# Transformer layer: attention, then top-2 gated feed-forward with layer norms

A Trainium2 kernel in raw Bass, and a series of changes to it. Each change is traced through the code, then its result is given.

The kernel queues instructions for five engines on `Line` objects; `sig` and `dma` return a mark, which is a semaphore and a count, and `wait` queues a wait unless `seen` shows that the line has already waited that far. After normalisation, QKV and attention, the feed-forward part runs eight blocks of 512 tokens with 40 weight steps each: 16 up-projection steps, four `fc1` steps and two times ten down-projection steps. In these steps each product is split by `mm3` into three matmuls of high and low halves, with weights passing through a `ring` of three slots. PSUM banks 0 to 3 take the up-projection and the first column half, and banks 4 to 7 take `top2`, `fc1` and the second half. `tail` normalises the block, adds the residual and stores it, queued through `later` during the next block, or after the loop for the last block.

## The inputs

The reference program's inputs, by name, type and shape:

~~~text
L0_attn_x: float32 [2, 2048, 1024]
L0_attn_Wqkv: float32 [1024, 768]
L0_attn_bqkv: float32 [768]
L0_attn_Wo: float32 [256, 1024]
L0_attn_bo: float32 [1024]
L0_ffn_gate_w: float32 [1024, 8]
L0_ffn_up_w: float32 [1024, 2048]
L0_ffn_down_w: float32 [2048, 1024]
L0_ffn_fc1_w: float32 [1024, 512]
L0_ffn_fc2_w: float32 [512, 1024]
L0_ffn_expert_w: float32 [512, 512]
L0_ffn_ln_gamma: float32 [1024]
L0_ffn_ln_beta: float32 [1024]
~~~

## The kernel

This version passes the check below. Parts that the changes do not touch are left out, as marked.

~~~python
from contextlib import ExitStack
import concourse.bass as bass
from concourse import mybir
ALU = mybir.AluOpType
ACT = mybir.ActivationFunctionType
AX = mybir.AxisListType
F32 = mybir.dt.float32
F32R = mybir.dt.float32r
I32 = mybir.dt.int32
H = 1024
S = 2048
NB = 2
T = NB * S
KJ = 8
EPS = 1e-5
BASE = 1152
KB = 1024
class Count:
    def __init__(self, sem):
        self.sem, self.n = sem, 0
class Line:
    def __init__(self, count):
        self.count, self.items, self.seen = count, [], {}
    def wait(self, *marks):
        for m in marks:
            if m is not None and self.seen.get(id(m[0]), 0) < m[1]:
                self.seen[id(m[0])] = m[1]
                self.items.append((None, m[0].sem, m[1]))
    def do(self, fn, *args, **kw):
        self.items.append((fn, args, kw, None, 0))
    def sig(self, fn, *args, **kw):
        self.count.n += 1
        self.items.append((fn, args, kw, self.count.sem, 1))
        return self.count, self.count.n
    def dma(self, fn, count, out, in_):
        count.n += 16
        self.items.append((fn, (out, in_), {}, count.sem, 16))
        return count, count.n
    def emit(self, eng):
        for it in self.items:
            if it[0] is None:
                eng.wait_ge(it[1], it[2])
            else:
                ins = it[0](*it[1], **it[2])
                if it[3] is not None:
                    ins.then_inc(it[3], it[4])
class Later:
    def __init__(self):
        self.gens = []
    def add(self, gen):
        self.gens.append(gen)
    def tick(self, n=1):
        while n and self.gens:
            n -= 1
            try:
                next(self.gens[0])
            except StopIteration:
                self.gens.pop(0)
                n += 1
    def drain(self):
        while self.gens:
            self.tick()
def layer(nc, x, wqkv, bqkv, wo, bo, gate, upw, fc1, down, expt, fc2, gamma, beta, ident_c, quad_c,
          x1d, x2d, qd, kd, vd, e2d, out):
    ctx = ExitStack()
    with ctx:
        def count(name):
            return Count(ctx.enter_context(nc.semaphore(name)))
        used = []
        def sb(name, shape, kb, dt=F32):
            used.append(name)
            return nc.alloc_sbuf_tensor_at(name, shape, dt, offset=BASE + int(kb * KB))
        pe, act, dve, pool = (Line(count(n)) for n in ("c_pe", "c_act", "c_dve", "c_pool"))
        sp = Line(None)
        V, A, G, E, D = nc.vector, nc.scalar, nc.gpsimd, nc.tensor, nc.sync.dma_start
        ps = ctx.enter_context(nc.psum_tensor("ps", [128, 8, 512], F32))
# ... lines 77 to 120 left out
        XI = [sb("xi0", [128, 16, 256], 192), sb("xi1", [128, 16, 256], 172)]
        XT = [sb("xt0", [128, 512], 208), sb("xt1", [128, 512], 210), sb("xt2", [128, 512], 168),
# ... lines 123 to 175 left out
        c_out = [count(f"d_out{i}") for i in range(4)]
        def mm3(o, ah, al, bh, bl, first, last, fin=False):
            pe.do(E.matmul, o, ah, bh, start=first, stop=False)
            pe.do(E.matmul, o, ah, bl, start=False, stop=False)
            if fin:
                return pe.sig(E.matmul, o, al, bh, start=False, stop=last)
            pe.do(E.matmul, o, al, bh, start=False, stop=last)
        def split(hi, lo, src, ready, low=None):
            act.wait(*ready)
            m = act.sig(A.copy, hi, src)
            line, eng = low or (dve, V)
            line.wait(m)
            return line.sig(eng.tensor_tensor, lo, src, hi.bitcast(F32), ALU.subtract)
        def rsqrt(v, y, t, ready, done):
            dve.wait(ready)
            m = dve.sig(V.tensor_scalar, t.bitcast(I32), v.bitcast(I32), 1, None, ALU.logical_shift_right)
            yield
            dve.wait(m)
            m = dve.sig(V.tensor_scalar, y.bitcast(I32), t.bitcast(I32), -1, 0x5F3759DF, ALU.mult, ALU.add)
            yield
            for _ in range(3):
                dve.wait(m)
                m = dve.sig(V.tensor_tensor, t, y, y, ALU.mult)
                yield
                dve.wait(m)
                m = dve.sig(V.scalar_tensor_tensor, t, t, -0.5, v, ALU.mult, ALU.mult)
                yield
                dve.wait(m)
                m = dve.sig(V.scalar_tensor_tensor, y, t, 1.5, y, ALU.add, ALU.mult)
                yield
            done.append(m)
        later = Later()
        m_xi = [None, None]
        m_xi_free = [None, None]
        def load_xi(slot, src, *ready, g0=0, g1=16, done=None):
            sp.wait(m_xi_free[slot], *ready)
            for i in range(4):
                m_xi[slot] = sp.dma(D, done or c_xi[slot], XI[slot][32 * i:32 * i + 32, g0:g1, :],
                                    src[32 * g0:32 * g1, 256 * i:256 * i + 256].rearrange("(g b) h -> b g h", b=32))
        st_free = [None] * 5
        st_n = [0]
        def stage_load(stages, src, *ready, cols=1024):
            s = st_n[0] % len(stages)
            st_n[0] += 1
            sp.wait(st_free[s], *ready)
            return s, stages[s], sp.dma(D, c_st[s], stages[s][:, 0:cols], src)
        m_et, m_f2 = [None] * 4, [[] for _ in range(4)]
        def load_et(k, low):
            s, t, m = stage_load(stageA, expt[k // 2, :, 512 * (k % 2):512 * (k % 2) + 512], cols=512)
            st_free[s] = m_et[k] = split(eth[:, k, :], etl[:, k, :], t[:, 0:512], [m], low)
        def load_f2(k, low, lo=0, hi=1024):
            s, t, m = stage_load(stageA, fc2[k, :, lo:hi], cols=hi - lo)
            st_free[s] = split(f2h[:, k, lo:hi], f2l[:, k, lo:hi], t[:, 0:hi - lo], [m], low)
            m_f2[k].append(st_free[s])
# ... lines 230 to 233 left out
        def stats1(c, g0, g1):
            dve.wait(m_xi[c % 2])
            m = None
            for g in range(g0, g1):
                m = dve.sig(V.bn_stats, st1[:, g, :], XI[c % 2][:, g, :])
            return m
        def aggr1(m, g0, g1):
            dve.wait(m)
            for g in range(g0, g1):
                m = dve.sig(V.bn_aggr, mv1[:, g, :], st1[:, g, :])
            return m
        def combine1a(m):
            pe.wait(m, m_cst, m_bank.get(6))
            return pe.sig(E.matmul, ps[:, 6, 0:32], quad[:, :], mv1[:, :, :].rearrange("p a b -> p (a b)"),
                          start=True, stop=True)
        def diff1(c, m):
            dve.wait(m)
            pv = ps[:, 6, 0:32].rearrange("p (a b) -> p a b", b=2)
            dve.wait(m_norm.get(c - 1))
            m1 = dve.sig(V.tensor_scalar, nmean1[:, :], pv[:, :, 0], -1.0, None, ALU.mult)
            m2 = dve.sig(V.tensor_scalar, var1[:, :], pv[:, :, 1], EPS, None, ALU.add)
            dve.wait(m1)
            m1 = dve.sig(V.tensor_tensor, dm1[:, :], mv1[:, :, 0], nmean1[:, :], ALU.add)
            dve.wait(m1)
            return dve.sig(V.tensor_tensor, dm1[:, :], dm1[:, :], dm1[:, :], ALU.mult), m2
        def combine1b(m):
            pe.wait(m)
            return pe.sig(E.matmul, ps[:, 6, 32:48], quad[:, :], dm1[:, :], start=True, stop=True)
        m_comb = []
        def rstd1(m, m2, done):
            dve.wait(m, m2)
            m = dve.sig(V.tensor_tensor, var1[:, :], var1[:, :], ps[:, 6, 32:48], ALU.add)
            m_comb.append(m)
            yield from rsqrt(var1[:, :], rst1[:, :], tmp1[:, :], m, done)
        def norm1(c, g0, g1, ready):
            pool.wait(ready)
            for g in range(g0, g1):
                xg = XI[c % 2][:, g, :]
                m_norm[c] = pool.sig(G.tensor_scalar, xg, xg, nmean1[:, g:g + 1], rst1[:, g:g + 1],
                                     ALU.add, ALU.mult)
        m_xt_free = [None] * 6
        def turn(slot, j, n, *ready):
            dve.wait(*ready, m_xt_free[n])
            m = dve.sig(V.transpose, XT[n][:, :].rearrange("p (g b) -> p g b", b=32), XI[slot][:, :, 32 * j:32 * j + 32])
            if j == 7:
                m_xi_free[slot] = m
            return m
        def slab(n, j, hi, lo, m_turn, hold, low):
            m_xt_free[n] = split(hi[:, j, :], lo[:, j, :], XT[n][:, :], [m_turn, hold], low)
            return m_xt_free[n]
        m_turn = {}
        def turn1(c, j):
            m_turn[c, j] = turn(c % 2, j, j % 4, m_norm[c], m_norm0 if c == 0 else None)
        def slab1(c, j):
            low = (pool, G) if c or j else (dve, V)
            m_slab[c, j] = slab(j % 4, j, xh, xl, m_turn[c, j], m_pe_slab.get((c - 1, j)), low)
# ... lines 290 to 293 left out
        m_b = []
        def e2_part(k, lt, hh):
            rws, cls = slice(128 * lt, 128 * lt + 128), slice(512 * hh, 512 * hh + 512)
            m_e2end[lt, hh] = mm3(ps[:, e2_bank[lt, hh], :], eth[:, k, rws], etl[:, k, rws], f2h[:, k, cls],
                                  f2l[:, k, cls], k == 0, k == 3, fin=k == 3)
        def e2_step(k, between=None):
            pe.wait(m_et[k], *m_f2[k])
            for lt in range(4):
                for hh in range(2):
                    if (lt, hh) != (3, 1):
                        e2_part(k, lt, hh)
                if lt == 0 and between:
                    m_b.append(between())
        def e2_evac(lt):
            for hh in range(2):
                bank = e2_bank[lt, hh]
                act.wait(m_e2end[lt, hh])
                m_bank[bank] = act.sig(A.copy, e2s[lt][:, 512 * hh:512 * hh + 512], ps[:, bank, :])
        def e2_store(lt):
            act.wait(m_bank[e2_bank[lt, 0]], m_bank[e2_bank[lt, 1]])
            for hh in range(2):
                m = act.dma(A.dma_start, c_e2, e2d[hh, lt // 2, :, lt % 2, :], e2s[lt][:, 512 * hh:512 * hh + 512])
            m_e2s.append(m)
# ... lines 317 to 349 left out
        def load_w(part, half, low):
            s, t, m = stage_load(stageA, wqkv[2 * part + half])
            cols = slice(256 * part, 256 * part + 256)
            hi, lo = (w[:, 4 * half:4 * half + 4, cols] for w in (wh, wl))
            src = t[:, :].rearrange("p (a b) -> p a b", a=4)
            act.wait(m)
            ma = act.sig(A.copy, hi, src)
            def rest():
                line, eng = low
                line.wait(ma)
                st_free[s] = m_w[part, half] = line.sig(eng.tensor_tensor, lo, src, hi.bitcast(F32), ALU.subtract)
            return rest
# ... lines 362 to 375 left out
        for g in range(16):
            xg = XI[0][:, g, :]
            line, eng = on_pool if g in (1, 3, 5, 7, 9, 11, 13) else on_dve
            line.wait(done[0])
            mn = line.sig(eng.tensor_scalar, xg, xg, nmean1[:, g:g + 1], rst1[:, g:g + 1], ALU.add, ALU.mult)
            if line is pool:
# ... lines 382 to 415 left out
        def qload(C, *ready):
            qc = 8 * order[C // 8] + C % 8
            sp.wait(m_qdone[qc], *ready)
            m_q[C] = sp.dma(D, c_q[C % 2], qs[C % 2][:, :, :, :].rearrange("p l d c -> p (l d c)").bitcast(F32),
                            qd[qc].rearrange("p l d c -> p (l d c)"))
# ... lines 421 to 438 left out
        def tok(g):
            return 2048 * order[g // 16] + 128 * (g % 16)
        def xload(C):
            for i in range(2):
                g = 2 * C + i
                sp.wait(m_stt.get(g - 2))
                if C == 0:
                    sp.wait(m_qsp, m_xi_free[1], m_xt_free[2], m_xt_free[3])
                m_xload[g] = sp.dma(D, c_x[i], xt[i][:, :], xf[tok(g):tok(g) + 128, :])
        def xadd(C, line=pool, eng=G):
            for i in range(2):
                g = 2 * C + i
                line.wait(m_xload[g], m_bob)
                m_xb[g] = line.sig(eng.tensor_tensor, xt[i][:, :], xt[i][:, :], bob[:, :], ALU.add)
        def x1x2(C):
            k = C % 2 if C < 11 else 0
            return x1s[k], x2s[k], k
        def last_x1x2(C, marks, i):
            c = [c for c in range(C) if x1x2(c)[2] == x1x2(C)[2]]
            return marks[2 * c[-1] + i] if c else None
        def ln2(C):
            x1t, x2t, k = x1x2(C)
            dve.wait(m_st2[1], m_st2[0])
            for i in range(2):
# ... lines 463 to 466 left out
                yield
            dve.wait(m, m_x2w.get(2 * C - 1))
            dve.sig(V.tensor_scalar, nm2[:, 0:2], mv2[:, :, 0], -1.0, None, ALU.mult)
            yield
# ... lines 471 to 474 left out
            for i in range(2):
                g = 2 * C + i
                pool.wait(done[0], m_stt[g], last_x1x2(C, m_x2st, i))
                m_x2w[g] = pool.sig(G.tensor_scalar, x2t[i][:, :], x1t[i][:, :], nm2[:, i:i + 1], rst2[:, i:i + 1],
                                    ALU.add, ALU.mult)
# ... lines 480 to 483 left out
        def s_unit(g, kb):
            C, i = divmod(g, 2)
            if kb == 0:
                pe.wait(m_q[C])
            pe.wait(m_kt[kb], m_sfree.get((g - 1, kb)))
            q, cols = qs[C % 2], slice(128 * i, 128 * i + 128)
            for d in range(2):
                m = mm3(ps[:, kb, :], q[:, 0, d, cols], q[:, 1, d, cols], kT[0][:, kb, d, :], kT[1][:, kb, d, :],
                        d == 0, d == 1, fin=d == 1)
            m_s[g, kb] = m
            dve.wait(m, m_nm.get(g - 1))
            m_mx[kb] = dve.sig(V.reduce_max, mx[:, kb:kb + 1], ps[:, kb, :], AX.X)
            later.tick()
# ... lines 497 to 499 left out
        def t_unit(g, u):
# ... lines 501 to 509 left out
            hi, lo = (pt[C % 2][p][:, 4 * u:4 * u + 4, 128 * i:128 * i + 128] for p in range(2))
            act.wait(m, m_pvend.get((C - 2, 1)))
            ma = act.sig(A.copy, hi, src)
            dve.wait(ma)
            m_tfree[u % 2] = m_pt[g, u] = dve.sig(V.tensor_tensor, lo, src, hi.bitcast(F32), ALU.subtract)
            later.tick()
        def softmax(g):
            dve.wait(*m_mx, m_exp.get(g - 1))
            m = dve.sig(V.reduce_max, nm[:, 4:5], mx[:, 0:4], AX.X)
            dve.wait(m)
            m_nm[g] = dve.sig(V.tensor_scalar, nm[:, 0:1], nm[:, 4:5], -1.0 / 16, None, ALU.mult)
            act.wait(m_nm[g], m_tr.get(g - 1), m_rsr.get(g - 1))
            for kb in range(4):
                m_exp[g] = m_sfree[g, kb] = act.sig(A.activation, prob[:, 512 * kb:512 * kb + 512], ps[:, kb, :],
                                                    ACT.Exp, bias=nm[:, 0:1], scale=1.0 / 16,
                                                    accum_out=rs[:, kb:kb + 1])
        def sums(g):
            dve.wait(m_exp[g])
            m_rsr[g] = dve.sig(V.reduce_sum, rs[:, 4:5], rs[:, 0:4], AX.X)
            dve.wait(m_rsr[g], m_stt.get(g - 8))
            m_rinv[g] = dve.sig(V.reciprocal, rinv[:, g % 8:g % 8 + 1], rs[:, 4:5])
        def pv_part(C, d, u):
            src = pt[C % 2]
            if u == 0:
                pe.wait(m_wfree if d else m_pvfree, m_vt[d])
            pe.wait(m_pt[2 * C, u], m_pt[2 * C + 1, u])
            for k in range(4 * u, 4 * u + 4):
                m = mm3(ps[:, 6 + d, 0:256], vv[0][:, d, k, :], vv[1][:, d, k, :], src[0][:, k, :],
                        src[1][:, k, :], k == 0, k == 15, fin=k == 15)
            if u == 3:
                m_pvend[C, d] = m
        def pv_evac(C, d):
            src = ps[:, 6 + d, 0:256]
            act.wait(m_pvend[C, d], m_wodone.get(C - 1), m_qsp)
            ma = act.sig(A.copy, aT[0][:, d, :], src)
            if C == 7:
                for p in range(2):
                    sp.wait(m_pvend[C, d])
                    m_vt[d] = sp.dma(D, c_vl[d], vv[p][:, d, :, :].rearrange("p k c -> p (k c)").bitcast(F32),
                                      vd[p, d].rearrange("p k c -> p (k c)"))
            dve.wait(ma)
            return dve.sig(V.tensor_tensor, aT[1][:, d, :], src, aT[0][:, d, :].bitcast(F32), ALU.subtract)
        def wo_units(C):
            nonlocal m_wfree
            for u in range(4):
                wo_next(C, u)
        def wo_next(C, u):
            nonlocal m_wfree
            if u % 2 == 0:
                m_wfree = wo_unit(C, u, 7, m_wfree)
            else:
                m_tfree[u // 2] = wo_unit(C, u, 4 + u // 2, m_tfree[u // 2])
# ... lines 562 to 576 left out
        def pv_second(C):
            for u in range(4):
                pv_part(C, 1, u)
                later.tick(2)
                if C == 14:
                    ffn_start[8 + u]()
            return pv_evac(C, 1)
# ... lines 584 to 607 left out
        for c in range(8):
# ... lines 609 to 611 left out
            for j in range(8):
                pe.wait(m_slab[c, j])
                for ct in range(4):
                    if j == 0:
                        pe.wait(m_qkfree[ct], m_bank.get(ct))
                    cols = slice(256 + 128 * ct, 384 + 128 * ct)
                    pe.wait(m_w[1 + ct // 2, j // 4])
# ... lines 619 to 652 left out
            for ct in (2, 3, 0, 1):
                d = ct % 2
                if ct >= 2:
                    hi, lo = kT[0][:, kb, d, :], kT[1][:, kb, d, :]
                    src, tgt = ps[:, ct, :], bias[:, ct:ct + 1]
                    act.wait(m_ksp.get(c - 4))
                    if c == 0:
                        act.wait(m_e2_out)
                else:
                    hi = qst[:, :, 0, d, :]
                    lo = qst[:, :, 1, d, :]
                    src, tgt = ps[:, ct, :].rearrange("p (c t) -> p c t", c=2), bias[:, ct:ct + 1]
                    act.wait(m_qsp)
                act.wait(m_ct[ct])
                ma = act.sig(A.activation, hi, src, ACT.Identity, bias=tgt, scale=1.0)
                dve.wait(ma)
                m_qkfree[ct] = dve.sig(V.scalar_tensor_tensor, lo, src, tgt, hi.bitcast(F32), ALU.add, ALU.subtract)
            m_k = m_kt[kb] = m_qkfree[3]
            if b == 0:
                sp.wait(m_k)
                for p in range(2):
                    m_ksp[c] = sp.dma(D, c_ksp, kd[p, kb], kT[p][:, kb, :, :].rearrange("p d c -> p (d c)").bitcast(F32))
            sp.wait(m_qkfree[1])
            for c2 in range(2):
                m_qsp = sp.dma(D, c_qsp, qd[2 * c + c2].rearrange("p l d c -> p (l d c)"),
                               qst[:, c2, :, :, :].rearrange("p l d c -> p (l d c)").bitcast(F32))
                m_qdone[2 * c + c2] = m_qsp
            for t in range(4):
                bank = 4 + t % 2
                pe.wait(m_vfree[t % 2], m_bank[bank])
                for j in range(8):
                    pe.wait(m_w[0, j // 4])
                    m = mm3(ps[:, bank, 0:256], xh[:, j, 128 * t:128 * t + 128], xl[:, j, 128 * t:128 * t + 128],
                            wh[:, j, 0:256], wl[:, j, 0:256], j == 0, j == 7, fin=j == 7 or t == 3)
                    if t == 3:
                        m_pe_slab[c, j] = m
# ... lines 689 to 695 left out
                pv = ps[:, bank, 0:256].rearrange("p (d c) -> p d c", d=2)
                act.wait(m, m_vsp.get(c - 4))
                if c == 0:
                    act.wait(m_e2_out)
                vhi, vlo = vv[0][:, :, 4 * kb + t, :], vv[1][:, :, 4 * kb + t, :]
                ma = act.sig(A.copy, vhi, pv)
                dve.wait(ma)
                m_vfree[t % 2] = m_tfree[t % 2] = m_v = dve.sig(V.tensor_tensor, vlo, pv, vhi.bitcast(F32), ALU.subtract)
                m_vt = [m_v, m_v]
                if c == 7 and t == 1:
                    for u in range(4):
                        pe.wait(m_qkfree[u])
                        s_unit(0, u)
                    softmax(0)
            if b == 0:
                sp.wait(m_v)
                for p in range(2):
                    m_vsp[c] = sp.dma(D, c_vsp, vd[p].rearrange("d p k c -> p d k c")[:, :, 4 * kb:4 * kb + 4, :],
                                      vv[p][:, :, 4 * kb:4 * kb + 4, :].bitcast(F32))
        NBK = 8
        PER = 40
        def rows(n):
            return 2048 * order[n // 4] + 512 * (n % 4)
        def tiles(n):
            return [4 * n + i for i in range(4)]
        m_gate = []
        m_x2 = {}
        m_fc1_end = {}
        m_lgd = {}
        m_logit = {}
        m_xi2 = {}
        def load_x2(n):
            load_xi(0, x2d[rows(n):rows(n) + 512, :], *[m_x2st[g] for g in tiles(n)], m_logit.get(n - 1),
                    *[m[g] for m in (m_x1st, m_x2st) for g in (18, 19)])
            m_xi2[n] = m_xi[0]
        m_turn2 = {}
        def turn2(n, j):
            m_turn2[n, j] = turn(0, j, j % 2 if n else (0, 1, 4, 5)[j % 4], m_xi2[n])
        def slab2(n, j):
            m_x2[n, j] = slab(j % 2 if n else (0, 1, 4, 5)[j % 4], j, x2h, x2l, m_turn2[n, j],
                              m_fc1_end[n - 1] if n else m_s[31, j // 2], on_dve if n else on_pool)
        def logits(n, lo, hi):
            dve.wait(m_xi2[n], m_gate[0], m_lgd.get(n - 1))
            for e in range(lo, hi):
                g, x = divmod(e, 8)
                dve.wait(m_junk[e % 2])
                m_logit[n] = m_junk[e % 2] = dve.sig(
                    V.tensor_tensor_reduce, out=junk[e % 2][:, :], in0=XI[0][:, g, :], in1=gateb[:, x, :],
                                     scale=1.0, scalar=0.0, op0=ALU.mult, op1=ALU.add, accum_out=lg[:, g, x:x + 1])
        def top2(n, bank_free):
            pe.wait(m_logit[n], *bank_free)
            m = m_lgd[n] = pe.sig(E.matmul, ps[:, 4, 0:128], quad[:, :], lg[:, :, :].rearrange("p a b -> p (a b)"),
                                  start=True, stop=True)
            yield
            dve.wait(m)
            for g in range(16):
                m = dve.sig(V.max, m8[:, g, :], ps[:, 4, 8 * g:8 * g + 8])
                if g % 4 == 3:
                    yield
            m_hifree[0] = m
            dve.wait(m)
            m = dve.sig(V.tensor_tensor, s1g[:, :], m8[:, :, 0], m8[:, :, 1], ALU.add)
            yield
            dve.wait(m)
            m = dve.sig(V.tensor_scalar, sx[:, :, :], s1g[:, :].unsqueeze(2).to_broadcast([128, 16, 32]), 4.0, None,
                        ALU.mult)
            yield
            dve.wait(m)
            m_sbc[n] = dve.sig(V.transpose, sbc[:, :], sx[:, :, :].rearrange("p a b -> p (a b)"))
        m_sbc = {}
        stg, rdy, fre = {}, {}, {}
        st_n[0] = 0
        st_free[:] = [None] * 5
        def src_of(K):
            k = K % PER
            if k < 16:
                return upw[k]
            if k < 20:
                return fc1[k - 16]
            p, k = divmod(k - 20, 10)
            if k < 8:
                return down[p, k]
            return e2d[p, k - 8].rearrange("p a b -> p (a b)")
        def fetch(K):
            if K < NBK * PER:
                k = K % PER
                hold = [m_e2_out] if K < PER and k >= 28 else []
                if K == 0:
                    hold = [m_s[29, 3]]
                if K == 1:
                    hold = [m_s[31, 3]]
                if K == 2:
                    hold = [m_x2[0, 6], m_x2[0, 7]]
                s, t, m = stage_load(stageF, src_of(K), *hold)
                stg[K] = (s, t, m)
        def weights(K, low=(pool, G)):
            if K < NBK * PER:
                s, t, m = stg.pop(K)
                if K == 0:
                    act.wait(m_tr[31])
                if K == 1:
                    act.wait(m_pvend[14, 1])
                rdy[K] = st_free[s] = split(ring[K % 3][0][:, :], ring[K % 3][1][:, :], t[:, :], [m, fre.get(K - 3)],
                                            low)
        m_hfree = [None] * 16
        m_h = {}
        m_lat = {}
        m_rl = [None, None]
        m_out = {}
        m_xbt = {}
        m_xr = [None] * 4
        m_end = {}
        m_oa = {}
        def tail(n, base):
            m3 = None
            for t in range(4):
                dve.wait(m_end[n, 1][t])
                m3 = dve.sig(V.bn_stats, st3[:, t, 1, :], ps[:, 4 + t, :])
            yield
            dve.wait(m3)
            for t in range(4):
                m3 = dve.sig(V.bn_aggr, mv3[:, t, :], st3[:, t, :, :].rearrange("p a b -> p (a b)"))
            dve.wait(m3)
            m_nm = dve.sig(V.tensor_scalar, nm3[:, 0:4], mv3[:, :, 0], -1.0, None, ALU.mult)
            m3 = dve.sig(V.tensor_scalar, var3[:, 0:4], mv3[:, :, 1], EPS, None, ALU.add)
            done = []
            for _ in rsqrt(var3[:, 0:4], rst3[:, 0:4], tmp3[:, 0:4], m3, done):
                pass
            yield
            if n == NBK - 1:
                mz = {}
                for hh in range(2):
                    for t in range(4):
                        act.wait(m_nm)
                        if hh:
                            z, src = ob[:, t, :], ps[:, 4 + t, :]
                            act.wait(*m_hlast)
                        else:
                            z = src = oa[:, t, :]
                        mz[t, hh] = act.sig(A.activation, z, src, ACT.Identity, bias=nm3[:, t:t + 1], scale=1.0)
                for hh in range(2):
                    cols = slice(512 * hh, 512 * hh + 512)
                    for t in range(4):
                        z = (ob if hh else oa)[:, t, :]
                        dve.wait(done[0], mz[t, hh])
                        md = dve.sig(V.scalar_tensor_tensor, z, z, rst3[:, t:t + 1], gam[:, cols], ALU.mult, ALU.mult)
                        line, eng = on_dve if t == 3 else on_pool
                        line.wait(md, m_xbt[n, t])
                        mz[t, hh] = line.sig(eng.tensor_tensor, xr[t][:, cols], z, xr[t][:, cols], ALU.add)
                        sp.wait(mz[t, hh])
                        m_out[n, t] = sp.dma(D, c_out[t], of[base + 128 * t:base + 128 * t + 128, cols], xr[t][:, cols])
                return
            for t0 in (0, 2):
                ms = {}
                for hh in range(2):
                    cols = slice(512 * hh, 512 * hh + 512)
                    for t in (t0, t0 + 1):
                        dve.wait(done[0], m_gb, ms.get(t))
                        src = oa[:, t, :] if hh == 0 else ps[:, 4 + t, :]
                        ms[t] = dve.sig(V.scalar_tensor_tensor, oa[:, t, :], src, mv3[:, t, 0:1], gam[:, cols],
                                        ALU.subtract, ALU.mult)
                        m_hifree[t] = ms[t]
                    for t in (t0, t0 + 1):
                        dve.wait(ms[t], m_xbt[n, t])
                        ms[t] = dve.sig(V.scalar_tensor_tensor, xr[t][:, cols], oa[:, t, :], rst3[:, t:t + 1],
                                        xr[t][:, cols], ALU.mult, ALU.add)
                    m_oa[n] = ms[t0 + 1]
                    yield
                for t in (t0, t0 + 1):
                    sp.wait(ms[t])
                    m_out[n, t] = sp.dma(D, c_out[t], of[base + 128 * t:base + 128 * t + 128, :], xr[t][:, :])
        def start_gate():
            sp.wait(m_pvend[14, 1])
            for i in range(4):
                m = sp.dma(D, c_gate, gateb[32 * i:32 * i + 32, :, :],
                           gate[:, 256 * i:256 * i + 256].partition_broadcast(32))
            m_gate.append(m)
            fetch(1)
        ffn_start = [
            None, start_gate, lambda: slab2(0, 4), lambda: slab2(0, 5),
            lambda: weights(0, on_dve), lambda: slab2(0, 6), lambda: slab2(0, 7), lambda: (fetch(2), fetch(3)),
            lambda: (fetch(0), turn2(0, 4)), lambda: turn2(0, 5), lambda: turn2(0, 6), lambda: turn2(0, 7),
        ]
# ... lines 879 to 883 left out
        for C in range(17):
            for i in range(2):
                g = 2 * C + i
                pc = C - 1
                if i == 1 and pc >= 0:
                    xload(pc)
                    if pc < 15:
# ... lines 891 to 893 left out
                if g == 18:
                    wo_units(pc - 1)
                    sums(17)
                    later.add(ln2(7))
                if 0 < g < 32 and g != 16:
                    for u in range(4):
                        s_unit(g, u)
# ... lines 901 to 919 left out
                if g == 15:
                    for kb in range(4):
                        for p in range(2):
                            sp.wait(m_s[15, kb])
                            m_kt[kb] = sp.dma(D, c_kl[kb],
                                              kT[p][:, kb, :, :].rearrange("p d c -> p (d c)").bitcast(F32), kd[p, kb])
                if g in (1, 2):
                    cols = slice(512 * (g - 1), 512 * g)
                    pe.wait(m_wos, m_bvb, m_bank[7], m_bob)
                    for d in range(2):
                        op = pe.sig if d else pe.do
                        m = op(E.matmul, ps[:, 7, :], bvb[:, d, :], wos[:, d, cols], start=d == 0, stop=d == 1)
                    dve.wait(m, m_bo)
                    m_bob = m_wfree = dve.sig(V.tensor_tensor, bob[:, cols], ps[:, 7, :], bob[:, cols], ALU.add)
                if i == 0 and pc >= 0 and g != 16:
                    pv_first(pc)
                if i == 1 and pc >= 0 and g != 17:
                    m_at = pv_second(pc)
                if g < 32 and g != 17:
                    sums(g)
                if g == 28:
                    load_x2(0)
                if g == 30:
                    for j in range(4):
                        turn2(0, j)
                if i == 1 and C + 2 < 16:
                    qload(C + 2, m_s[2 * C + 1, 3])
        later.drain()
        xadd(15, dve, V)
        for K in (1, 2):
            weights(K)
            fetch(K + 3)
        for u, (bank, free) in enumerate(((7, m_at), (4, m_tfree[0]), (5, m_tfree[1]), (6, m_pvfree))):
            m_wl.append(wo_unit(15, u, bank, free))
        later.add(ln2(15))
        sp.wait(*m_wl)
        sp.dma(D, c_gb, gam[:, :], gamma.partition_broadcast(128))
        m_gb = sp.dma(D, c_gb, bet[:, :], beta.partition_broadcast(128))
        m_upfree = [m_sfree[31, i] for i in range(4)]
        m_hifree = [m_wl[1], m_wl[2], m_wl[3], m_wl[0]]
        for n in range(NBK):
            base = rows(n)
            for k in range(PER):
                K = PER * n + k
                pe.wait(rdy[K])
                wh_, wl_ = ring[K % 3]
                if k < 20:
                    bank = k % 4 if k < 16 else 4 + k - 16
                    if k < 16:
                        pe.wait(m_upfree[bank])
                    else:
                        pe.wait(m_hifree[bank - 4])
                    wv = [w[:, :].rearrange("p (j c) -> p j c", j=8) for w in (wh_, wl_)]
                    for j in range(8):
                        pe.wait(m_x2[n, j])
                        m = mm3(ps[:, bank, :], wv[0][:, j, :], wv[1][:, j, :], x2h[:, j, :], x2l[:, j, :],
                                j == 0, j == 7, fin=j == 7)
                    fre[K] = m
                    src = ps[:, bank, :]
                    if k == 19:
                        m_fc1_end[n] = m
                    r = relu[k % 2]
                    if k < 16:
                        act.wait(m, m_rl[k % 2])
                        ma = act.sig(A.activation, r[:, :], src, ACT.Relu)
                        m_upfree[bank] = ma
                        weights(K + 3)
                        fetch(K + 6)
                        dve.wait(ma)
                        md = dve.sig(V.tensor_tensor, r[:, :], r[:, :], r[:, :], ALU.mult)
                        dst = hT[k]
                        hold = m_hfree[k]
                    else:
                        dve.wait(m, m_sbc[n], m_rl[k % 2])
                        md = dve.sig(V.tensor_tensor, r[:, :], src, sbc[:, :], ALU.mult)
                        m_hifree[bank - 4] = md
                        weights(K + 3)
                        fetch(K + 6)
                        dst = latT[k - 16]
                        hold = m_end.get((n - 1, 1), [None])[-1]
                    act.wait(md, hold)
                    ma = act.sig(A.copy, dst[0][:, :], r[:, :])
                    dve.wait(ma)
                    m_rl[k % 2] = m_h[n, k] = dve.sig(V.tensor_tensor, dst[1][:, :], r[:, :], dst[0][:, :].bitcast(F32),
                                                      ALU.subtract)
                else:
                    p, kk = divmod(k - 20, 10)
                    wv = [w[:, :].rearrange("p (a c) -> p a c", a=2) for w in (wh_, wl_)]
                    ends = []
                    for a in range(2):
                        src = hT[2 * kk + a] if kk < 8 else latT[2 * (kk - 8) + a]
                        for t in range(4):
                            pe.wait(m_h[n, 2 * kk + a])
                            if kk == 0 and a == 0:
                                pe.wait(m_upfree[t] if p == 0 else m_hifree[t])
                            lastk = kk == 9 and a == 1
                            m = mm3(ps[:, 4 * p + t, :], src[0][:, 128 * t:128 * t + 128],
                                    src[1][:, 128 * t:128 * t + 128], wv[0][:, a, :], wv[1][:, a, :],
                                    kk == 0 and a == 0, lastk, fin=lastk or (a == 1 and t == 3))
                            ends.append(m)
                    fre[K] = m
                    weights(K + 3)
                    fetch(K + 6)
                    m_hlast = ends
                    if kk == 9:
                        m_end[n, p] = ends[4:]
                    if p == 1:
                        if kk < 8:
                            m_hfree[2 * kk] = m_hfree[2 * kk + 1] = m
                    if p == 0 and kk == 9:
                        for t in range(4):
                            act.wait(ends[4 + t], m_oa.get(n - 1))
                            ma = act.sig(A.copy, oa[:, t, :], ps[:, t, :])
                            m_upfree[t] = ma
                            dve.wait(ma)
                            dve.sig(V.bn_stats, st3[:, t, 0, :], oa[:, t, :])
                if k < 6 and n >= 1:
                    later.tick()
                if n == 0:
                    if k < 8:
                        later.tick(3)
                    if k < 13:
                        logits(0, 10 * k, min(10 * k + 10, 128))
                if k == (14 if n == 0 else 8):
                    later.drain()
                    later.add(top2(n, [m_hifree[0]]))
                if k in (10, 11, 12, 13):
                    later.tick(2)
                if k == 15:
                    later.drain()
                if k == 20 and n + 1 < NBK:
                    load_x2(n + 1)
                if k in (21, 24, 27, 30):
                    t = (k - 21) // 3
                    sp.wait(m_out.get((n - 1, t)))
                    if n == 0:
                        sp.wait(*m_x1st.values(), *m_x2st.values())
                    m_xr[t] = sp.dma(D, c_xr[t], xr[t][:, :], x1d[base + 128 * t:base + 128 * t + 128, :])
                if k in (23, 26, 29, 32):
                    t = (k - 23) // 3
                    pool.wait(m_xr[t], m_gb)
                    m_xbt[n, t] = pool.sig(G.tensor_tensor, xr[t][:, :], xr[t][:, :], bet[:, :], ALU.add)
                if 23 <= k < 31 and n + 1 < NBK:
                    turn2(n + 1, k - 23)
                    slab2(n + 1, k - 23)
                if 24 <= k < 40 and n + 1 < NBK:
                    logits(n + 1, 8 * (k - 24), 8 * (k - 23))
            later.add(tail(n, base))
        later.drain()
        sp.wait(*[m_out[7, t] for t in range(4)], m_e2_out, m_qsp)
        block = ctx.enter_context(nc.Block())
        @block.sync
        def _(eng):
            sp.emit(eng)
        @block.scalar
        def _(eng):
            act.emit(eng)
        @block.vector
        def _(eng):
            dve.emit(eng)
        @block.gpsimd
        def _(eng):
            pool.emit(eng)
        @block.tensor
        def _(eng):
            pe.emit(eng)
def kernel(**inputs):
    import numpy as _np
# ... lines 1088 to 1091 left out
    def interleave(w):
        n = w.shape[1]
        return w.reshape(4, 8, 32, n).transpose(0, 2, 1, 3).reshape(128, 8, n)
    wq = interleave(v["L0_attn_Wqkv"])
    wq = _np.concatenate([wq[:, :, 512:], wq[:, :, :512]], axis=2)
    lay = {
# ... lines 1098 to 1111 left out
        "quad": (_np.tile(_np.eye(32), (4, 4)) / 4).astype(_np.float32),
# ... lines 1113 to 1115 left out
    for name, a in lay.items():
        a = _np.ascontiguousarray(a)
        arrays[f"in_{name}_dram"] = a
        args.append(nc.dram_tensor(f"in_{name}_dram", a.shape, _mybir.dt.from_np(a.dtype), kind="ExternalInput").ap())
    f32 = _mybir.dt.float32
    for name, shape in (("x1d", (4096, 1024)), ("x2d", (4096, 1024)), ("qd", (16, 128, 2, 2, 256)),
                        ("kd", (2, 4, 128, 1024)), ("vd", (2, 2, 128, 16, 128)), ("e2d", (2, 2, 128, 2, 512))):
        args.append(nc.dram_tensor(name, shape, f32, kind="Internal").ap())
    args.append(nc.dram_tensor("out_0_dram", v["L0_attn_x"].shape, f32, kind="ExternalOutput").ap())
# ... lines 1125 to 1128 left out
~~~

## The check

Each version is built for the chip and then run in the instruction-level simulator with its race detector on. The run must end, and the outputs must be finite and agree with the reference within bounds. A version can fail by a data race (a PSUM bank conflict among them), a semaphore race, a deadlock, NaN or inf, wrong values, a read of memory that it has not written, or a refusal by the build. The simulator fills memory that was never written with NaN and refuses most reads of bytes that still belong to an earlier tile.

## Change 1, to the kernel above

~~~diff
--- before.py
+++ after.py
@@ -1028,7 +1028,7 @@
                             m_hfree[2 * kk] = m_hfree[2 * kk + 1] = m
                     if p == 0 and kk == 9:
                         for t in range(4):
-                            act.wait(ends[4 + t], m_oa.get(n - 1))
+                            act.wait(ends[t], m_oa.get(n - 1))
                             ma = act.sig(A.copy, oa[:, t, :], ps[:, t, :])
                             m_upfree[t] = ma
                             dve.wait(ma)
~~~

The copies of the first column half from `ps` into `oa` now wait on `ends[t]` instead of `ends[4 + t]`. Two things are to be checked: whether `act` is already held behind the last matmul into banks 0 to 3 when the copies run, and whether `m_upfree[t]` still marks a copy that read a finished bank.

At `kk == 9` the flag is `fin=lastk or (a == 1 and t == 3)`. For `a == 0` both terms are false and `mm3` returns None, so `ends[0]` to `ends[3]` are None and `Line.wait` skips them. The new argument queues no wait.

Ahead of the copies the step sets `fre[K] = m`, where `m` is `ends[7]`, and calls `weights(K + 3)`. K is 40n + 29, so the argument is at most 312, below 320, and `split` runs with the `fre` entry three steps back, which is this step's own. Its `act.wait(*ready)` precedes the four copies on `act`. The TensorE page of the Trainium skill states that matmuls complete in program order, so `ends[7]` covers banks 0 to 3. `seen` would drop a wait on `ends[4 + t]` here.

The copy behind `m_upfree[t]` therefore reads bank t after its `lastk` matmul. The `p == 1` steps write banks 4 to 7, and the next write to bank t, at `k == t` of the following block, waits on `m_upfree[bank]`. The wait on `m_oa.get(n - 1)` is unchanged.

Verdict: it passes the check.

Result: the version passed the check.

## Change 2, to the kernel above

~~~diff
--- before.py
+++ after.py
@@ -822,29 +822,6 @@
             for _ in rsqrt(var3[:, 0:4], rst3[:, 0:4], tmp3[:, 0:4], m3, done):
                 pass
             yield
-            if n == NBK - 1:
-                mz = {}
-                for hh in range(2):
-                    for t in range(4):
-                        act.wait(m_nm)
-                        if hh:
-                            z, src = ob[:, t, :], ps[:, 4 + t, :]
-                            act.wait(*m_hlast)
-                        else:
-                            z = src = oa[:, t, :]
-                        mz[t, hh] = act.sig(A.activation, z, src, ACT.Identity, bias=nm3[:, t:t + 1], scale=1.0)
-                for hh in range(2):
-                    cols = slice(512 * hh, 512 * hh + 512)
-                    for t in range(4):
-                        z = (ob if hh else oa)[:, t, :]
-                        dve.wait(done[0], mz[t, hh])
-                        md = dve.sig(V.scalar_tensor_tensor, z, z, rst3[:, t:t + 1], gam[:, cols], ALU.mult, ALU.mult)
-                        line, eng = on_dve if t == 3 else on_pool
-                        line.wait(md, m_xbt[n, t])
-                        mz[t, hh] = line.sig(eng.tensor_tensor, xr[t][:, cols], z, xr[t][:, cols], ALU.add)
-                        sp.wait(mz[t, hh])
-                        m_out[n, t] = sp.dma(D, c_out[t], of[base + 128 * t:base + 128 * t + 128, cols], xr[t][:, cols])
-                return
             for t0 in (0, 2):
                 ms = {}
                 for hh in range(2):
~~~

The branch of `tail` written for the last block is removed, so that block takes the general path. Two things are to be checked: whether `oa`, `mv3` and banks 4 to 7 of `ps` hold the last block's finished values until that path has read them, and whether each store behind `m_out[7, t]` waits for both column halves of `xr[t]`.

The first half in `oa[:, t, :]` is copied by `act` at `kk == 9`, and `dve.wait(ma)` stands on `dve` before the tail's reads. No ninth block exists, so after that only the tail writes `oa`. Its `hh == 1` write waits on `ms.get(t)`, the mark of the `xr[t]` update that read the first half. `mv3` is written by `V.bn_aggr`, followed by `dve.wait(m3)`. Bank 4 + t is read behind `dve.wait(m_end[n, 1][t])`, and `pe` queues no matmul after `k == 39` of block 7. All three keep their values until they are read.

For each pair `t0`, the stores come after both turns of the `hh` loop. By then `ms[t]` is the mark of the second `xr[t][:, cols]` update, which itself follows the first through `ms.get(t)`. Both updates wait on `m_xbt[n, t]`, so the load and the `bet` addition are in. `sp.wait(ms[t])` therefore covers all 1024 columns of one store. The final `later.drain()` queues the whole tail, and `m_out[7, t]` exists for all four t when `sp` waits on it.

Verdict: it passes the check.

Result: the version passed the check.

## Change 3, to the kernel above

~~~diff
--- before.py
+++ after.py
@@ -722,6 +722,7 @@
         m_x2 = {}
         m_fc1_end = {}
         m_lgd = {}
+        m_sb = {}
         m_logit = {}
         m_xi2 = {}
         def load_x2(n):
@@ -752,7 +753,7 @@
                 m = dve.sig(V.max, m8[:, g, :], ps[:, 4, 8 * g:8 * g + 8])
                 if g % 4 == 3:
                     yield
-            m_hifree[0] = m
+            m_sb[n] = m
             dve.wait(m)
             m = dve.sig(V.tensor_tensor, s1g[:, :], m8[:, :, 0], m8[:, :, 1], ALU.add)
             yield
~~~

The mark of the last `V.max` in `top2` goes into a new dictionary `m_sb` instead of `m_hifree[0]`. Two things are to be checked: whether the `fc1` matmul into bank 4 at `k == 16` is ordered after every `V.max` read of that bank, and whether `m_hifree[0]` still names the last reader of bank 4 wherever it is waited on.

In block 0 `top2` is added at `k == 14`, and `later.drain()` queues all of it at `k == 15`. Its matmul writes `ps[:, 4, 0:128]`, and sixteen `V.max` read bank 4 after `dve.wait(m)`. On `dve` they stand behind the square and subtraction of `k == 15`, which wait for `act`. The next `pe` entries are the `mm3` matmuls of `k == 16`, whose bank is `4 + k - 16`, again 4. They wait on `rdy[16]`, `m_hifree[0]` and `m_x2[0, j]`. `rdy[16]` was made at `k == 13`, and `m_x2[0, j]` was already waited for at `k == 0`, so neither follows a `V.max`.

That leaves `m_hifree[0]`. It is still `m_wl[1]`, which `top2` has just waited on, so `seen` drops it. No printed line waits on `m_sb`. `m_hifree[bank - 4] = md` names a current reader again, but after those matmuls.

TensorE runs on into bank 4 while `V.max` is pending: the first `start=True` replaces the logits. Writes and reads meet in one bank and quadrant unordered, which the PSUM page of the Trainium skill calls a collision.

Verdict: it fails with a data race.

Result: the version failed with a data race.

~~~text
PsumBankConflict: PSUM bank conflict (core 0): DVE READ(ps) and the earlier PE WRITE(ps) both use PSUM bank 4, partitions 0-31, and nothing orders them: the earlier instruction is PE instruction #5249 and engine DVE is only synchronized with PE instructions through #5237. Two engines may not access one 2048-byte PSUM bank within the same 32-partition quadrant at the same time, reads included and whether or not their bytes overlap (here partitions 0-127 on PE and 0-127 on DVE): the bank is one single-ported RAM per partition and the hardware does not arbitrate. On trn2 the NEFF runs to completion and NRT reports TRAINIUM_NC_ERROR_TYPE_PSUM_COLLISION (NRT_EXEC_COMPLETED_WITH_ERR, code 1004), a colliding read can return corrupted data and a colliding Activation or DVE write is mostly dropped; measured for every pairing of a PE write, an Activation read or write and a DVE read or write in one block, clean across quadrants and across banks. Order the two with a semaphore wait, or put them on different banks. (neuron-cc's scheduler fences such pairs, in a pass concourse does not run; Tile serializes the accesses to each PSUM bank.)
[cut]
~~~
